# Layer norm, ReLU, masked eight-head attention, projection, second norm, residual

A Trainium2 kernel in raw Bass, and a series of changes to it. Each change is traced through the code, then its result is given.

Each engine runs its own instruction stream, and explicit semaphores order them: a prologue, then batch 0, a loop over the middle batches, and the last batch. One batch is 64 slots; in each slot the tensor engine computes one row block's scores, the vector engine masks and normalises, the scalar engine takes the exponential and evacuates PSUM, and `FILL` places projection, transpose, query/key or value work in between. `PREPARE` lists the work units done ahead for the next batch, and the prologue runs the same list for batch 0. The normalised activations and `w_qkv` are held as high and low fp16 parts whose products are summed in PSUM, in `ps_f`. `ps_s` holds scores, `ps_t` transposed probabilities and `ps_o` the attention output of one chunk of 256 rows.

## The reference

~~~python
import numpy as np
import jax
import jax.numpy as jnp
def _softmax(x, axis=-1):
    return jax.nn.softmax(x, axis=axis)
def _gelu(x):
    return jax.nn.gelu(x, approximate=True)
def _silu(x):
    return jax.nn.silu(x)
def _sigmoid(x):
    return jax.nn.sigmoid(x)
def _layernorm(x, axis=-1, eps=1e-5):
    m = jnp.mean(x, axis=axis, keepdims=True)
    v = jnp.var(x, axis=axis, keepdims=True)
    return (x - m) / jnp.sqrt(v + eps)
def _scatter_add(tgt, idx, src, axis=0):
    return tgt.at[idx].add(src)
def _segment_sum(src, seg, n):
    return jax.ops.segment_sum(src, seg, n)
kernel_name = 'mk_adj_preln_d1_adj_512_03c6d8'
def setup_inputs(seed: int = 0):
    np.random.seed(seed)
    _w = jnp.asarray
    def _rec_inputs():
        import jax
        import jax.numpy as jnp
        _gk = jax.random.key(seed)
        x = 7.34e-05 + 1 * jax.random.normal(jax.random.fold_in(_gk, 1), (16, 1024, 512), jnp.float32)
        _w = (1.0 + jnp.arange(1024, dtype=jnp.float32)) ** -0.5
        _w = _w / _w.mean()
        _pij = jnp.clip(0.015625 * _w[:, None] * _w[None, :], 0.0, 1.0)
        _a = jax.random.uniform(jax.random.fold_in(_gk, 2), (1024, 1024)) < _pij
        _a = jnp.logical_or(_a, jnp.swapaxes(_a, -1, -2))
        _a = jnp.logical_or(_a, jnp.eye(1024, dtype=bool))
        _af = _a.astype(jnp.float32)
        adj = _af
        return x, adj
    x, adj = _rec_inputs()
    def _L0_gnn_setup():
        import jax, jax.numpy as jnp
        import numpy as np
        B, N, D, H = (16, 1025, 512, 8)
        LN_EPS = 1e-05
        def _make_mask(key, n):
            n_proto = n - 1
            adj = jax.random.bernoulli(key, 0.03, (n_proto, n_proto)).astype(jnp.float32)
            adj = jnp.clip(adj + adj.T + jnp.eye(n_proto, dtype=jnp.float32), 0.0, 1.0)
            mask = jnp.zeros((n, n), dtype=jnp.float32)
            mask = mask.at[0, :].set(1.0).at[:, 0].set(1.0)
            mask = mask.at[1:, 1:].set(adj)
            return mask
        key = jax.random.key(seed)
        ks = jax.random.split(key, 7)
        s = 1.0 / np.sqrt(D)
        return {'x': jax.random.normal(ks[0], (B, N, D), dtype=jnp.float32), 'w_qkv': jax.random.uniform(ks[1], (D, 3 * D), dtype=jnp.float32, minval=-s, maxval=s), 'w_proj': jax.random.uniform(ks[2], (D, D), dtype=jnp.float32, minval=-s, maxval=s), 'b_proj': jnp.zeros((D,), dtype=jnp.float32), 'ln_gamma': jnp.ones((D,), dtype=jnp.float32), 'ln_beta': jnp.zeros((D,), dtype=jnp.float32), 'attn_mask': _make_mask(ks[3], N)}
    _L0_gnn_all = _L0_gnn_setup()
    _L0_gnn_in = {k: v for k, v in _L0_gnn_all.items() if k in ('w_qkv', 'w_proj', 'b_proj', 'ln_gamma', 'ln_beta', )}
    del _L0_gnn_all
    return {
        "x": x,
        "adj": adj,
        "L0_gnn_w_qkv": _L0_gnn_in["w_qkv"],
        "L0_gnn_w_proj": _L0_gnn_in["w_proj"],
        "L0_gnn_b_proj": _L0_gnn_in["b_proj"],
        "L0_gnn_ln_gamma": _L0_gnn_in["ln_gamma"],
        "L0_gnn_ln_beta": _L0_gnn_in["ln_beta"],
    }
def reference(x, adj, L0_gnn_w_qkv, L0_gnn_w_proj, L0_gnn_b_proj, L0_gnn_ln_gamma, L0_gnn_ln_beta):
    import jax
    import jax.numpy as jnp
    def _L0_gnn_ref(x, w_qkv, w_proj, b_proj, ln_gamma, ln_beta, attn_mask):
        import jax, jax.numpy as jnp
        import numpy as np
        B, N, D, H = (16, 1025, 512, 8)
        LN_EPS = 1e-05
        def _make_mask(key, n):
            n_proto = n - 1
            adj = jax.random.bernoulli(key, 0.03, (n_proto, n_proto)).astype(jnp.float32)
            adj = jnp.clip(adj + adj.T + jnp.eye(n_proto, dtype=jnp.float32), 0.0, 1.0)
            mask = jnp.zeros((n, n), dtype=jnp.float32)
            mask = mask.at[0, :].set(1.0).at[:, 0].set(1.0)
            mask = mask.at[1:, 1:].set(adj)
            return mask
        b, n, d = x.shape
        hd = d // H
        scale = hd ** (-0.5)
        qkv = (x @ w_qkv).reshape(b, n, 3, H, hd).transpose(2, 0, 3, 1, 4)
        q, k, v = (qkv[0], qkv[1], qkv[2])
        attn = jnp.einsum('bhnd,bhmd->bhnm', q, k) * scale
        attn = jnp.where(attn_mask[None, None] == 0, -jnp.inf, attn)
        attn = jax.nn.softmax(attn, axis=-1)
        o = jnp.einsum('bhnm,bhmd->bhnd', attn, v).transpose(0, 2, 1, 3).reshape(b, n, d)
        o = o @ w_proj + b_proj
        mu = jnp.mean(o, axis=-1, keepdims=True)
        var = jnp.mean(jnp.square(o - mu), axis=-1, keepdims=True)
        ln = (o - mu) * jax.lax.rsqrt(var + LN_EPS) * ln_gamma + ln_beta
        return o + ln
    h = jnp.maximum(_layernorm(x, axis=-1), 0.0)
    x = x + _L0_gnn_ref(h, L0_gnn_w_qkv, L0_gnn_w_proj, L0_gnn_b_proj, L0_gnn_ln_gamma, L0_gnn_ln_beta, adj)
    return x
_drawn_inputs = setup_inputs
def setup_inputs(seed=0):
    import zlib
    import numpy as np
    out = dict(_drawn_inputs(seed))
    spreads = {'L0_gnn_b_proj': (0.0, 0.1), 'L0_gnn_ln_gamma': (1.0, 0.2), 'L0_gnn_ln_beta': (0.0, 0.1)}
    factors = {}
    for name, (base, spread) in spreads.items():
        noise = np.random.default_rng([zlib.crc32(name.encode()), seed]).standard_normal(out[name].shape)
        drawn = base * np.exp(spread * noise) if base else spread * noise
        out[name] = jnp.asarray(drawn.astype(out[name].dtype))
    for name, factor in factors.items():
        out[name] = (out[name] * factor).astype(out[name].dtype)
    return out
~~~

## The kernel

This version passes the check below.

~~~python
from contextlib import ExitStack
import numpy as np
import concourse.bass as bass
from concourse import mybir
P = 128
B, N, D = 16, 1024, 512
HEADS = 8
HD = D // HEADS
TILES = N // P
KT = D // P
PAIRS = HEADS // 2
STEPS = 2 * TILES
CHUNKS = TILES // 2
SLOTS = PAIRS * STEPS
HALF = N // 2
XRING = 4
F32 = mybir.dt.float32
F32R = mybir.dt.float32r
F16 = mybir.dt.float16
BF16 = mybir.dt.bfloat16
I32 = mybir.dt.int32
ALU = mybir.AluOpType
ACT = mybir.ActivationFunctionType
AX_X = mybir.AxisListType.X
RMAX = bass.bass_isa.ReduceOp.max
EPS = 1e-5
ATT_SCALE = float(HD) ** -0.5
MASKED = -1e30
HUGE = 3e38
H_SCALE_LOG2 = 8
W_TOP_LOG2 = 13
MANT = 23
PROJ_AT = (1, 3, 6, 9, 11, 14, 17, 19)
HT_AT = (43, 44, 45, 46, 48, 49, 51, 52)
QK_AT = ((53, 55, 59, 62), (4, 8, 12, 21), (23, 25, 27, 33), (37, 39, 41, 42))
V_AT = ((47, 50, 57, 61), (29, 31, 35, 36))
FILL = {}
for t in range(TILES):
    FILL[PROJ_AT[t]] = ("proj", t)
    FILL[HT_AT[t]] = ("ht", t)
for n, slots in enumerate(QK_AT):
    for i, s in enumerate(slots):
        FILL[s] = ("qk", n, i)
for n, slots in enumerate(V_AT):
    for i, s in enumerate(slots):
        FILL[s] = ("v", n, i)
assert len(FILL) == 2 * TILES + 4 * (len(QK_AT) + len(V_AT))
def for_next(unit):
    return unit[0] == "ht" or unit[0] in ("qk", "v") and unit[1] == 0
PREPARE = [FILL[s] for s in sorted(FILL) if for_next(FILL[s])]
def build(nc, x, adj, w_qkv, w_proj, b_proj, gamma, beta, out):
    x_tiles = x.rearrange("b (t p) d -> (b t) p d", p=P)
    out_tiles = out.rearrange("b (t p) d -> (b t) p d", p=P)
    with ExitStack() as ctx:
        def sb(name, shape, dt):
            return ctx.enter_context(nc.sbuf_tensor(name, shape, dt))
        def psum(name, shape, dt):
            return ctx.enter_context(nc.psum_tensor(name, shape, dt))
        def sem(name):
            return ctx.enter_context(nc.semaphore(name))
        mask = sb("mask", [P, TILES, N], BF16)
        w_hi = sb("w_hi", [P, KT, 3 * D], F16)
        w_lo = sb("w_lo", [P, KT, 3 * D], F16)
        w_out = sb("w_out", [P, KT, D], F32)
        bias_b = sb("bias_b", [P, D], F32)
        gamma_b = sb("gamma_b", [P, D], F32)
        beta_b = sb("beta_b", [P, D], F32)
        ident = sb("ident", [P, P], F32)
        ht_hi = sb("ht_hi", [P, KT, N], F16)
        ht_lo = sb("ht_lo", [P, KT, N], F16)
        q_st = sb("q_st", [P, 2, 2, N], F32R)
        k_st = sb("k_st", [P, 2, 2, N], F32R)
        k_sw = sb("k_sw", [P, 2, 2, N], F32R)
        v = sb("v", [P, 2, TILES, 2 * P], F32)
        probs = sb("probs", [P, 2, N], F32)
        pt = sb("pt", [P, 2, 2, TILES, 2 * P], F32)
        ot = sb("ot", [P, PAIRS, N], F32)
        xt = sb("xt", [P, XRING, D], F32)
        o_t = sb("o_t", [P, 2, D], F32)
        norm_t = sb("norm_t", [P, D], F32)
        neg_max = sb("neg_max", [P, 2], F32)
        row_sum = sb("row_sum", [P, 2], F32)
        inv_sum = sb("inv_sum", [P, 2], F32)
        x_st = sb("x_st", [P, 2, 6], F32)
        x_mv = sb("x_mv", [P, 2, 2], F32)
        x_aff = sb("x_aff", [P, 2, 4], F32)
        o_st = sb("o_st", [P, 2, 6], F32)
        o_mv = sb("o_mv", [P, 2, 2], F32)
        o_aff = sb("o_aff", [P, 2, 2], F32)
        minus_half = sb("minus_half", [P, 1], F32)
        minus_one = sb("minus_one", [P, 1], F32)
        eps = sb("eps", [P, 1], F32)
        w_amax = sb("w_amax", [P, 8], F32)
        w_exp = sb("w_exp", [P, 4], I32)
        w_stage = pt[:].rearrange("p a h t n -> p (a h t n)")[:, 0:KT * 3 * D].rearrange(
            "p (k n) -> p k n", k=KT)
        adj_stage = pt[:].rearrange("p a h t n -> p (a h t n)").rearrange("p (t n) -> p t n", t=TILES)
        w_abs = v[:].rearrange("p a t n -> p (a t n)")[:, 0:3 * D].bitcast(I32)
        ps_s = psum("ps_s", [P, 2, N], F32)
        ps_t = psum("ps_t", [P, 2, 4, P], F32)
        ps_o = psum("ps_o", [P, 2 * P], F32)
        ps_f = psum("ps_f", [P, HALF], F32)
        x_loaded = [sem(f"x_loaded{r}") for r in range(XRING)]
        out_stored = [sem(f"out_stored{r}") for r in range(XRING)]
        k_swapped = [sem(f"k_swapped{i}") for i in range(4)]
        w_loaded = sem("w_loaded")
        adj_loaded = sem("adj_loaded")
        w_out_loaded = sem("w_out_loaded")
        bias_loaded = sem("bias_loaded")
        gamma_loaded = sem("gamma_loaded")
        beta_loaded = sem("beta_loaded")
        zeroed = sem("zeroed")
        ident_ready = sem("ident_ready")
        consts_ready = sem("consts_ready")
        w_prep = sem("w_prep")
        w_max_ready = sem("w_max_ready")
        w_ready = sem("w_ready")
        mask_ready = sem("mask_ready")
        scores_ready = sem("scores_ready")
        masked = sem("masked")
        exp_ready = sem("exp_ready")
        inverted = sem("inverted")
        probs_ready = sem("probs_ready")
        transposed = sem("transposed")
        pt_ready = sem("pt_ready")
        heads_ready = sem("heads_ready")
        ot_ready = sem("ot_ready")
        done = {k: sem(f"{k}_done") for k in ("ht", "qk", "v", "proj")}
        high = {k: sem(f"{k}_high") for k in ("ht", "qk")}
        read = {k: sem(f"{k}_read") for k in ("ht", "qk", "v", "proj")}
        x_stats = sem("x_stats")
        x_moments = sem("x_moments")
        x_var = sem("x_var")
        x_neg = sem("x_neg")
        x_dev = sem("x_dev")
        x_affine = sem("x_affine")
        h_ready = sem("h_ready")
        o_stats = sem("o_stats")
        o_moments = sem("o_moments")
        o_var = sem("o_var")
        o_dev = sem("o_dev")
        o_normed = sem("o_normed")
        x_plus_beta = sem("x_plus_beta")
        x_plus_o = sem("x_plus_o")
        o_gamma = sem("o_gamma")
        out_ready = sem("out_ready")
        carried = sem("carried")
        block = ctx.enter_context(nc.Block())
        def count(unit, b):
            if unit[0] == "proj":
                return (b - 1) * TILES + unit[1] + 1
            if unit[0] == "ht":
                return (b + 1) * TILES + unit[1] + 1
            ahead = 1 if unit[1] == 0 else 0
            if unit[0] == "qk":
                return ((b + ahead) * PAIRS + unit[1]) * 4 + unit[2] + 1
            return ((b + ahead) * 2 + unit[1]) * 4 + unit[2] + 1
        def units_of(b, first, last):
            return {s: u for s, u in FILL.items()
                    if not (first and u[0] == "proj") and not (last and for_next(u))}
        def since(eng, signal, n):
            if isinstance(n, int) and n <= 0:
                return
            eng.wait_ge(signal, n)
        def carry_wait():
            nc.vector.sem_inc(carried, 1)
        def ln_load(b, t):
            if isinstance(b, int) and b == 0:
                return t // XRING + 1
            return 4 * b - 2 + t // XRING + 1
        def res_load(b, t):
            if isinstance(b, int) and b == B - 1:
                return 4 * b + 2 + t // XRING + 1
            return 4 * b + 4 + t // XRING + 1
        def stores(b, t):
            return 2 * b + t // XRING + 1
        def run(engine_loop, batch):
            batch(0, True, False)
            with engine_loop(1, B - 1) as b:
                batch(b, False, False)
            batch(B - 1, False, True)
        @block.sync
        def _(sp):
            def load_ln(b, t):
                r = t % XRING
                if t >= XRING:
                    sp.wait_ge(done["ht"], count(("ht", t - XRING), b - 1))
                elif not (isinstance(b, int) and b <= 1):
                    sp.wait_ge(out_stored[r], 16 * stores(b - 2, t + XRING))
                elif b == 1:
                    sp.wait_ge(done["ht"], count(("ht", t + XRING), -1))
                sp.dma_start(xt[:, r, :], x_tiles[b * TILES + t]).then_inc(x_loaded[r], 16)
            def load_res(b, t):
                r = t % XRING
                if t >= XRING or (isinstance(b, int) and b == B - 1):
                    before = stores(b, t - XRING) if t >= XRING else stores(b - 1, t + XRING)
                    sp.wait_ge(out_stored[r], 16 * before)
                else:
                    sp.wait_ge(done["ht"], count(("ht", t + XRING), b))
                sp.dma_start(xt[:, r, :], x_tiles[b * TILES + t]).then_inc(x_loaded[r], 16)
            def store(b, t):
                r = t % XRING
                sp.wait_ge(out_ready, b * TILES + t + 1)
                sp.dma_start(out_tiles[b * TILES + t], xt[:, r, :]).then_inc(out_stored[r], 16)
            def swap(unit, b):
                _, pair, i = unit
                a = pair % 2
                sp.wait_ge(read["qk"], count(unit, b))
                for side in range(2):
                    to = slice(side * HD, side * HD + HD)
                    fro = slice((1 - side) * HD, (1 - side) * HD + HD)
                    keys = slice(i * HALF, (i + 1) * HALF)
                    sp.dma_start(k_sw[to, a, :, keys].bitcast(F32),
                                 k_st[fro, a, :, keys].bitcast(F32)).then_inc(k_swapped[2 * i + side], 16)
            def batch(b, first, last):
                units = units_of(b, first, last)
                for s in range(SLOTS):
                    unit = units.get(s - 1)
                    if unit and unit[0] == "qk" and unit[2] < 2:
                        swap(unit, b)
                    for t in range(TILES):
                        if not first and s == PROJ_AT[t] + 4:
                            store(b - 1, t)
                    for t in range(TILES):
                        if not first and s == max(0, PROJ_AT[t] - 4):
                            load_res(b - 1, t)
                        if not last and s == HT_AT[t] - 4:
                            load_ln(b + 1, t)
            for t in range(XRING):
                sp.dma_start(xt[:, t, :], x_tiles[t]).then_inc(x_loaded[t], 16)
            for row, tile, signal in ((b_proj, bias_b, bias_loaded), (gamma, gamma_b, gamma_loaded),
                                      (beta, beta_b, beta_loaded)):
                sp.dma_start(tile[:], row.rearrange("(a n) -> a n", a=1).broadcast_to([P, D])).then_inc(signal, 16)
            sp.dma_start(w_stage, w_qkv.rearrange("(k p) n -> p k n", p=P)).then_inc(w_loaded, 16)
            sp.wait_ge(w_ready, 2)
            sp.dma_start(adj_stage, adj.rearrange("(t p) n -> p t n", p=P)).then_inc(adj_loaded, 16)
            for t in range(XRING, TILES):
                load_ln(0, t)
            sp.dma_start(w_out[:], w_proj.rearrange("(k p) n -> p k n", p=P)).then_inc(w_out_loaded, 16)
            for unit in PREPARE:
                if unit[0] == "qk" and unit[2] < 2:
                    swap(unit, -1)
            run(sp.Fori, batch)
            for t in range(TILES):
                load_res(B - 1, t)
                if t >= 1:
                    store(B - 1, t - 1)
            store(B - 1, TILES - 1)
            for r in range(XRING):
                sp.wait_ge(out_stored[r], 16 * stores(B - 1, XRING + r))
        @block.tensor
        def _(pe):
            def scores(b, w, s):
                g = b * SLOTS + w * STEPS + s
                a, h, j = w % 2, s % 2, 2 * (s // 4) + s % 4 // 2
                if s == 0:
                    pe.wait_ge(read["qk"], (b * PAIRS + w) * 4 + 3)
                    for i in range(4):
                        pe.wait_ge(k_swapped[i], 16 * (b * PAIRS + w + 1))
                if s == STEPS // 2:
                    pe.wait_ge(read["qk"], (b * PAIRS + w) * 4 + 4)
                since(pe, exp_ready, g - 1)
                for n in range(2):
                    keys = slice(n * HALF, (n + 1) * HALF)
                    q = q_st[:, a, h, j * P:(j + 1) * P]
                    nc.tensor.matmul(ps_s[:, s % 2, keys], q, k_sw[:, a, h, keys], start=True, stop=False)
                    last = nc.tensor.matmul(ps_s[:, s % 2, keys], q, k_st[:, a, h, keys], start=False, stop=True)
                last.then_inc(scores_ready, 1)
            def transposes(g, parity):
                pe.wait_ge(probs_ready, g + 1)
                for half in range(2):
                    since(pe, pt_ready, 2 * g - 1 + half)
                    for i in range(4):
                        t = half * 4 + i
                        last = nc.tensor.transpose(ps_t[:, half, i, :], probs[:, parity, t * P:(t + 1) * P], ident[:])
                    last.then_inc(transposed, 1)
            def values(b, w, c, part):
                n = (b * PAIRS + w) * CHUNKS + c
                if part == 0:
                    pe.wait_ge(pt_ready, 8 * (n + 1))
                    since(pe, ot_ready, n)
                    if c == 0 and w % 2 == 0:
                        pe.wait_ge(read["v"], (b * 2 + w // 2 + 1) * 4)
                for t in (2 * part, 2 * part + 1):
                    for h in range(2):
                        col = (w % 2) * P + h * HD
                        last = nc.tensor.matmul(ps_o[h * HD:(h + 1) * HD, :], v[:, w // 2, t, col:col + HD],
                                                pt[:, c % 2, h, t, :], start=(t == 0), stop=(t == TILES - 1))
                if part == 3:
                    last.then_inc(heads_ready, 1)
            def split_matmuls(dst, stationary, moving):
                n = 0
                for k in range(KT):
                    for sa, mo in ((0, 1), (1, 0), (0, 0)):
                        last = nc.tensor.matmul(dst, stationary(k, sa), moving(k, mo),
                                                start=(n == 0), stop=(n == 3 * KT - 1))
                        n += 1
                return last
            def do(unit, b, before):
                if before:
                    pe.wait_ge(read[before[0][0]], count(*before))
                kind = unit[0]
                w_, h_ = (w_hi, w_lo), (ht_hi, ht_lo)
                if kind == "proj":
                    t = unit[1]
                    pe.wait_ge(ot_ready, ((b - 1) * PAIRS + PAIRS - 1) * CHUNKS + t // 2 + 1)
                    for k in range(KT):
                        last = nc.tensor.matmul(ps_f[:], ot[:, k, t * P:(t + 1) * P], w_out[:, k, :],
                                                start=(k == 0), stop=(k == KT - 1))
                elif kind == "ht":
                    t = unit[1]
                    pe.wait_ge(h_ready, count(unit, b))
                    for k in range(KT):
                        last = nc.tensor.transpose(ps_f[:, k * P:(k + 1) * P],
                                                   xt[:, t % XRING, k * P:(k + 1) * P], ident[:])
                elif kind == "qk":
                    _, pair, i = unit
                    col = (D if i < 2 else 0) + pair * P
                    rows = slice(i % 2 * HALF, (i % 2 + 1) * HALF)
                    last = split_matmuls(ps_f[:], lambda k, part: w_[part][:, k, col:col + P],
                                         lambda k, part: h_[part][:, k, rows])
                else:
                    _, half, i = unit
                    col = 2 * D + half * 2 * P
                    for e in range(2):
                        rows = slice((2 * i + e) * P, (2 * i + e + 1) * P)
                        last = split_matmuls(ps_f[:, e * 2 * P:(e + 1) * 2 * P],
                                             lambda k, part: h_[part][:, k, rows],
                                             lambda k, part: w_[part][:, k, col:col + 2 * P])
                last.then_inc(done[kind], 1)
            def batch(b, first, last):
                units = units_of(b, first, last)
                before = (PREPARE[-1], b - 1)
                for s in range(SLOTS):
                    g = b * SLOTS + s
                    scores(b, s // STEPS, s % STEPS)
                    if s >= 2 or not first:
                        transposes(g - 2, s % 2)
                    c, part = divmod(s - 6, 4)
                    if c >= 0:
                        values(b, c // CHUNKS, c % CHUNKS, part)
                    elif not first:
                        values(b - 1, PAIRS - 1, CHUNKS + c, part)
                    if s in units:
                        do(units[s], b, before)
                        before = (units[s], b)
            pe.wait_ge(ident_ready, 1)
            before = None
            for unit in PREPARE:
                if unit == next(u for u in PREPARE if u[0] != "ht"):
                    pe.wait_ge(w_ready, 2)
                do(unit, -1, before)
                before = (unit, -1)
            pe.wait_ge(w_out_loaded, 16)
            run(pe.Fori, batch)
            for g in range(B * SLOTS - 2, B * SLOTS):
                transposes(g, g % 2)
            for part in (2, 3):
                values(B - 1, PAIRS - 1, CHUNKS - 2, part)
            for part in range(4):
                values(B - 1, PAIRS - 1, CHUNKS - 1, part)
            before = (("qk", PAIRS - 1, 3), B - 1)
            for t in range(TILES):
                do(("proj", t), B, before)
                before = (("proj", t), B)
        @block.vector
        def _(dve):
            def normalise(g, parity):
                dve.wait_ge(exp_ready, g + 1)
                nc.vector.reciprocal(inv_sum[:, parity:parity + 1], row_sum[:, parity:parity + 1]).then_inc(inverted, 1)
                dve.wait_ge(inverted, g + 1)
                nc.vector.tensor_scalar(probs[:, parity, :], probs[:, parity, :], inv_sum[:, parity:parity + 1],
                                        None, ALU.mult).then_inc(probs_ready, 1)
            def mask_and_max(g, s):
                dve.wait_ge(scores_ready, g + 1)
                carry_wait()
                j = 2 * (s // 4) + s % 4 // 2
                nc.vector.tensor_tensor_reduce(ps_s[:, s % 2, :], ps_s[:, s % 2, :], mask[:, j, :], -ATT_SCALE,
                                               HUGE, ALU.add, ALU.min, neg_max[:, s % 2:s % 2 + 1]).then_inc(masked, 1)
            def take(unit, b):
                kind, n = unit[0], count(unit, b)
                dve.wait_ge(done[kind], n)
                if kind == "proj":
                    t = unit[1]
                    dve.wait_ge(x_plus_o, n)
                    nc.vector.tensor_tensor(o_t[:, t % 2, :], ps_f[:], bias_b[:], ALU.add).then_inc(read[kind], 1)
                    dve.wait_ge(read[kind], n)
                    nc.vector.bn_stats(o_st[:, t % 2, :], o_t[:, t % 2, :]).then_inc(o_stats, 1)
                    dve.wait_ge(o_stats, n)
                    carry_wait()
                    nc.vector.bn_aggr(o_mv[:, t % 2, :], o_st[:, t % 2, :]).then_inc(o_moments, 1)
                elif kind == "ht":
                    rows = slice(unit[1] * P, (unit[1] + 1) * P)
                    dve.wait_ge(high[kind], n)
                    nc.vector.scalar_tensor_tensor(
                        out=ht_lo[:, :, rows], in0=ps_f[:].rearrange("p (k n) -> p k n", k=KT),
                        scalar=2.0 ** H_SCALE_LOG2, in1=ht_hi[:, :, rows], op0=ALU.mult,
                        op1=ALU.subtract).then_inc(read[kind], 1)
                elif kind == "qk":
                    _, pair, i = unit
                    dst = k_st if i < 2 else q_st
                    rows = slice(i % 2 * HALF, (i % 2 + 1) * HALF)
                    dve.wait_ge(high[kind], n)
                    for h in range(2):
                        here = slice(h * HD, (h + 1) * HD)
                        there = slice((1 - h) * HD, (1 - h) * HD + HD)
                        last = nc.vector.scalar_tensor_tensor(
                            out=dst[there, pair % 2, h, rows], in0=ps_f[here, :], scalar=w_exp[here, 2:3].bitcast(F32),
                            in1=dst[here, pair % 2, h, rows].bitcast(F32), op0=ALU.mult, op1=ALU.subtract)
                    last.then_inc(read[kind], 1)
                else:
                    _, half, i = unit
                    nc.vector.tensor_scalar(v[:, half, 2 * i:2 * i + 2, :], ps_f[:].rearrange("p (e n) -> p e n", e=2),
                                            w_exp[:, 2:3].bitcast(F32), None, ALU.mult).then_inc(read[kind], 1)
            def standardise(b, t):
                n = b * TILES + t + 1
                dve.wait_ge(o_dev, n)
                since(dve, out_ready, n - 1)
                nc.vector.tensor_scalar(norm_t[:], o_t[:, t % 2, :], o_mv[:, t % 2, 0:1], o_aff[:, t % 2, 1:2],
                                        ALU.subtract, ALU.mult).then_inc(o_normed, 1)
            def x_statistics(b, t):
                n = b * TILES + t + 1
                dve.wait_ge(x_loaded[t % XRING], 16 * ln_load(b, t))
                since(dve, x_affine, n - 2)
                nc.vector.bn_stats(x_st[:, t % 2, :], xt[:, t % XRING, :]).then_inc(x_stats, 1)
                dve.wait_ge(x_stats, n)
                carry_wait()
                nc.vector.bn_aggr(x_mv[:, t % 2, :], x_st[:, t % 2, :]).then_inc(x_moments, 1)
            def batch(b, first, last):
                units = units_of(b, first, last)
                for s in range(SLOTS):
                    g = b * SLOTS + s
                    if s - 1 in units:
                        take(units[s - 1], b)
                    mask_and_max(g, s % STEPS)
                    if s >= 1 or not first:
                        normalise(g - 1, (s - 1) % 2)
                    for t in range(TILES):
                        if not first and s == PROJ_AT[t] + 2:
                            standardise(b - 1, t)
                        if not last and s == HT_AT[t] - 2:
                            x_statistics(b + 1, t)
            def power_of_two(step):
                nc.vector.tensor_scalar(w_exp[:, 0:1], w_amax[:, 5:6].bitcast(I32), 0x7F800000, None,
                                        ALU.bitwise_and).then_inc(w_prep, 1)
                dve.wait_ge(w_prep, step + 1)
                nc.vector.tensor_scalar(w_exp[:, 3:4], w_exp[:, 0:1], float(40 << MANT), None,
                                        ALU.max).then_inc(w_prep, 1)
                dve.wait_ge(w_prep, step + 2)
                nc.vector.tensor_scalar(w_exp[:, 1:2], w_exp[:, 3:4], -1.0, float((254 + W_TOP_LOG2) << MANT),
                                        ALU.mult, ALU.add).then_inc(w_prep, 1)
                nc.vector.tensor_scalar(w_exp[:, 2:3], w_exp[:, 3:4], float(-((W_TOP_LOG2 + H_SCALE_LOG2) << MANT)),
                                        None, ALU.add).then_inc(w_prep, 1)
                dve.wait_ge(w_prep, step + 4)
            for t in range(2):
                x_statistics(0, t)
            dve.wait_ge(w_loaded, 16)
            for k in range(KT):
                if k:
                    dve.wait_ge(w_prep, 2 * k)
                nc.vector.tensor_scalar(w_abs, w_stage[:, k, :].bitcast(I32), 0x7FFFFFFF, None,
                                        ALU.bitwise_and).then_inc(w_prep, 1)
                dve.wait_ge(w_prep, 2 * k + 1)
                nc.vector.tensor_reduce(w_amax[:, k:k + 1], w_abs.bitcast(F32), AX_X, ALU.max).then_inc(w_prep, 1)
            dve.wait_ge(w_prep, 2 * KT)
            nc.vector.tensor_reduce(w_amax[:, 4:5], w_amax[:, 0:KT], AX_X, ALU.max).then_inc(w_prep, 1)
            dve.wait_ge(w_max_ready, 1)
            power_of_two(2 * KT + 1)
            nc.vector.tensor_scalar(w_hi[:], w_stage, w_exp[:, 1:2].bitcast(F32), None, ALU.mult).then_inc(w_ready, 1)
            dve.wait_ge(w_ready, 1)
            nc.vector.scalar_tensor_tensor(
                out=w_lo[:].rearrange("p k n -> p (k n)"), in0=w_stage.rearrange("p k n -> p (k n)"),
                scalar=w_exp[:, 1:2].bitcast(F32), in1=w_hi[:].rearrange("p k n -> p (k n)"),
                op0=ALU.mult, op1=ALU.subtract).then_inc(w_ready, 1)
            for unit in PREPARE:
                if unit[0] == "ht" and unit[1] + 2 < TILES:
                    x_statistics(0, unit[1] + 2)
                take(unit, -1)
            dve.wait_ge(adj_loaded, 16)
            nc.vector.tensor_scalar(mask[:], adj_stage, 0.0, MASKED, ALU.is_equal, ALU.mult).then_inc(mask_ready, 1)
            dve.wait_ge(mask_ready, 1)
            dve.wait_ge(bias_loaded, 16)
            run(dve.Fori, batch)
            normalise(B * SLOTS - 1, 1)
            for t in range(TILES + 1):
                if t < TILES:
                    if t >= 2:
                        dve.wait_ge(o_normed, (B - 1) * TILES + t - 1)
                    take(("proj", t), B)
                if t:
                    standardise(B - 1, t - 1)
        @block.scalar
        def _(act):
            def high_part(unit, b):
                kind, n = unit[0], count(unit, b)
                act.wait_ge(done[kind], n)
                if kind == "ht":
                    rows = slice(unit[1] * P, (unit[1] + 1) * P)
                    nc.scalar.activation(ht_hi[:, :, rows], ps_f[:].rearrange("p (k n) -> p k n", k=KT),
                                         ACT.Copy, scale=2.0 ** H_SCALE_LOG2).then_inc(high[kind], 1)
                else:
                    _, pair, i = unit
                    dst = k_st if i < 2 else q_st
                    rows = slice(i % 2 * HALF, (i % 2 + 1) * HALF)
                    for h in range(2):
                        here = slice(h * HD, (h + 1) * HD)
                        last = nc.scalar.activation(dst[here, pair % 2, h, rows], ps_f[here, :], ACT.Copy,
                                                    scale=w_exp[here, 2:3].bitcast(F32))
                    last.then_inc(high[kind], 1)
            def copy_transposed(g, s, n):
                if s % 4 == 0:
                    since(act, heads_ready, n - 1)
                h, c, col = s % 2, s // 4 % 2, s % 4 // 2 * P
                for half in range(2):
                    act.wait_ge(transposed, 2 * g + half + 1)
                    nc.scalar.activation(pt[:, c, h, half * 4:half * 4 + 4, col:col + P], ps_t[:, half, :, :],
                                         ACT.Copy).then_inc(pt_ready, 1)
            def copy_heads(b, w, c):
                act.wait_ge(heads_ready, (b * PAIRS + w) * CHUNKS + c + 1)
                nc.scalar.activation(ot[:, w, c * 2 * P:(c + 1) * 2 * P], ps_o[:],
                                     ACT.Copy).then_inc(ot_ready, 1)
            def exponential(g, parity):
                act.wait_ge(masked, g + 1)
                since(act, transposed, 2 * (g - 1))
                nc.scalar.activation(probs[:, parity, :], ps_s[:, parity, :], ACT.Exp,
                                     bias=neg_max[:, parity:parity + 1], scale=-1.0,
                                     accum_out=row_sum[:, parity:parity + 1]).then_inc(exp_ready, 1)
            def relu_norm(b, t):
                act.wait_ge(x_affine, b * TILES + t + 1)
                nc.scalar.activation(xt[:, t % XRING, :], xt[:, t % XRING, :], ACT.Relu,
                                     bias=x_aff[:, t % 2, 3:4], scale=x_aff[:, t % 2, 1:2]).then_inc(h_ready, 1)
            def batch(b, first, last):
                units = units_of(b, first, last)
                for s in range(SLOTS):
                    g = b * SLOTS + s
                    if s - 1 in units and units[s - 1][0] in ("ht", "qk"):
                        high_part(units[s - 1], b)
                    if s % 4 == 2:
                        c = (s - 10) // 4
                        if c >= 0:
                            copy_heads(b, c // CHUNKS, c % CHUNKS)
                        elif not first:
                            copy_heads(b - 1, PAIRS - 1, CHUNKS + c)
                    if s >= 2 or not first:
                        copy_transposed(g - 2, (s - 2) % STEPS, b * (SLOTS // 4) + (s - 2) // 4)
                    exponential(g, s % 2)
                    for t in range(TILES):
                        if not last and s == HT_AT[t] - 1:
                            relu_norm(b + 1, t)
            relu_norm(0, 0)
            for unit in PREPARE:
                if unit[0] == "ht" and unit[1] + 1 < TILES:
                    relu_norm(0, unit[1] + 1)
                if unit[0] != "v":
                    high_part(unit, -1)
            run(act.Fori, batch)
            for g in range(B * SLOTS - 2, B * SLOTS):
                copy_transposed(g, g % STEPS, g // 4)
            for c in (CHUNKS - 2, CHUNKS - 1):
                copy_heads(B - 1, PAIRS - 1, c)
        @block.gpsimd
        def _(pool):
            def x_scale_and_shift(b, t):
                n, a = b * TILES + t + 1, t % 2
                pool.wait_ge(x_moments, n)
                since(pool, h_ready, n - 2)
                nc.gpsimd.tensor_tensor(x_aff[:, a, 0:1], x_mv[:, a, 1:2], eps[:], ALU.add).then_inc(x_var, 1)
                nc.gpsimd.tensor_tensor(x_aff[:, a, 2:3], x_mv[:, a, 0:1], minus_one[:], ALU.mult).then_inc(x_neg, 1)
                pool.wait_ge(x_var, n)
                nc.gpsimd.tensor_tensor(x_aff[:, a, 1:2], x_aff[:, a, 0:1], minus_half[:], ALU.pow).then_inc(x_dev, 1)
                pool.wait_ge(x_neg, n)
                pool.wait_ge(x_dev, n)
                nc.gpsimd.tensor_tensor(x_aff[:, a, 3:4], x_aff[:, a, 2:3], x_aff[:, a, 1:2],
                                        ALU.mult).then_inc(x_affine, 1)
            def add_beta(b, t):
                n, r = b * TILES + t + 1, t % XRING
                pool.wait_ge(x_loaded[r], 16 * res_load(b, t))
                nc.gpsimd.tensor_tensor(xt[:, r, :], xt[:, r, :], beta_b[:], ALU.add).then_inc(x_plus_beta, 1)
            def finish(b, t):
                n, r, a = b * TILES + t + 1, t % XRING, t % 2
                pool.wait_ge(o_moments, n)
                nc.gpsimd.tensor_tensor(o_aff[:, a, 0:1], o_mv[:, a, 1:2], eps[:], ALU.add).then_inc(o_var, 1)
                pool.wait_ge(o_var, n)
                nc.gpsimd.tensor_tensor(o_aff[:, a, 1:2], o_aff[:, a, 0:1], minus_half[:], ALU.pow).then_inc(o_dev, 1)
                pool.wait_ge(x_plus_beta, n)
                nc.gpsimd.tensor_tensor(xt[:, r, :], xt[:, r, :], o_t[:, a, :], ALU.add).then_inc(x_plus_o, 1)
                pool.wait_ge(o_normed, n)
                nc.gpsimd.tensor_tensor(norm_t[:], norm_t[:], gamma_b[:], ALU.mult).then_inc(o_gamma, 1)
                pool.wait_ge(o_gamma, n)
                pool.wait_ge(x_plus_o, n + 2)
                nc.gpsimd.tensor_tensor(xt[:, r, :], xt[:, r, :], norm_t[:], ALU.add).then_inc(out_ready, 1)
            def batch(b, first, last):
                if not first:
                    add_beta(b - 1, 0)
                    for t in range(TILES):
                        if t + 1 < TILES:
                            add_beta(b - 1, t + 1)
                        finish(b - 1, t)
                if not last:
                    for t in range(TILES):
                        x_scale_and_shift(b + 1, t)
            nc.gpsimd.memset(ident[:], 0.0).then_inc(zeroed, 1)
            for tile, value in ((minus_half, -0.5), (minus_one, -1.0), (eps, EPS)):
                nc.gpsimd.memset(tile[:], value).then_inc(consts_ready, 1)
            for a in range(2):
                nc.gpsimd.memset(o_t[:, a, :], 0.0).then_inc(x_plus_o, 1)
            pool.wait_ge(zeroed, 1)
            nc.gpsimd.affine_select(out=ident[:], in_=ident[:], compare_op=ALU.not_equal, fill=1.0, base=0,
                                    pattern=[[-1, P]], channel_multiplier=1).then_inc(ident_ready, 1)
            pool.wait_ge(consts_ready, 3)
            x_scale_and_shift(0, 0)
            x_scale_and_shift(0, 1)
            pool.wait_ge(w_prep, 2 * KT + 1)
            nc.gpsimd.partition_all_reduce(w_amax[:, 5:6], w_amax[:, 4:5], P, RMAX).then_inc(w_max_ready, 1)
            for t in range(2, TILES):
                x_scale_and_shift(0, t)
            pool.wait_ge(beta_loaded, 16)
            pool.wait_ge(gamma_loaded, 16)
            run(pool.Fori, batch)
            add_beta(B - 1, 0)
            for t in range(TILES):
                if t + 1 < TILES:
                    add_beta(B - 1, t + 1)
                finish(B - 1, t)
INPUTS = ("x", "adj", "L0_gnn_w_qkv", "L0_gnn_w_proj", "L0_gnn_b_proj", "L0_gnn_ln_gamma", "L0_gnn_ln_beta")
def kernel(**inputs):
    import concourse.bacc as bacc
    from concourse.bass_utils import run_bass_kernel_spmd
    nc = bacc.Bacc("TRN2", target_bir_lowering=False, num_devices=1)
    arrays, args = {}, []
    for name in INPUTS:
        a = np.ascontiguousarray(inputs[name])
        arrays[f"in_{name}"] = a
        args.append(nc.dram_tensor(f"in_{name}", a.shape, mybir.dt.from_np(a.dtype), kind="ExternalInput").ap())
    args.append(nc.dram_tensor("out", (B, N, D), F32, kind="ExternalOutput").ap())
    build(nc, *args)
    r = run_bass_kernel_spmd(nc, [arrays], core_ids=[0])
    return r.results[0]["out"]
~~~

## The check

Each version is built for the chip and then run in the instruction-level simulator with its race detector on. The run must end, and the outputs must be finite and agree with the reference within bounds. A version can fail by a data race (a PSUM bank conflict among them), a semaphore race, a deadlock, NaN or inf, wrong values, a read of memory that it has not written, or a refusal by the build. The simulator fills memory that was never written with NaN and refuses most reads of bytes that still belong to an earlier tile.

## Change 1, to the kernel above

~~~diff
--- before.py
+++ after.py
@@ -98,7 +98,7 @@
         w_abs = v[:].rearrange("p a t n -> p (a t n)")[:, 0:3 * D].bitcast(I32)
         ps_s = psum("ps_s", [P, 2, N], F32)
         ps_t = psum("ps_t", [P, 2, 4, P], F32)
-        ps_o = psum("ps_o", [P, 2 * P], F32)
+        ps_o = psum("ps_o", [P, 2, 2 * P], F32)
         ps_f = psum("ps_f", [P, HALF], F32)
         x_loaded = [sem(f"x_loaded{r}") for r in range(XRING)]
         out_stored = [sem(f"out_stored{r}") for r in range(XRING)]
@@ -284,7 +284,7 @@
                 for t in (2 * part, 2 * part + 1):
                     for h in range(2):
                         col = (w % 2) * P + h * HD
-                        last = nc.tensor.matmul(ps_o[h * HD:(h + 1) * HD, :], v[:, w // 2, t, col:col + HD],
+                        last = nc.tensor.matmul(ps_o[h * HD:(h + 1) * HD, c % 2, :], v[:, w // 2, t, col:col + HD],
                                                 pt[:, c % 2, h, t, :], start=(t == 0), stop=(t == TILES - 1))
                 if part == 3:
                     last.then_inc(heads_ready, 1)
@@ -517,7 +517,7 @@
                                          ACT.Copy).then_inc(pt_ready, 1)
             def copy_heads(b, w, c):
                 act.wait_ge(heads_ready, (b * PAIRS + w) * CHUNKS + c + 1)
-                nc.scalar.activation(ot[:, w, c * 2 * P:(c + 1) * 2 * P], ps_o[:],
+                nc.scalar.activation(ot[:, w, c * 2 * P:(c + 1) * 2 * P], ps_o[:, c % 2, :],
                                      ACT.Copy).then_inc(ot_ready, 1)
             def exponential(g, parity):
                 act.wait_ge(masked, g + 1)
~~~

The change gives `ps_o` a second half, and `values` writes, and `copy_heads` reads, the half picked by `c % 2`. Two things are to be checked: whether the `ot_ready` wait in `values` keeps a `start=True` matmul off the bank until `copy_heads` has read the other half, and whether the larger `ps_o` and `ps_f` fit in PSUM with every matmul output inside one bank.

`values` numbers chunks `n = (b * PAIRS + w) * CHUNKS + c` and at `part == 0` executes `since(pe, ot_ready, n)`. The copy of chunk n - 1 is the increment that takes `ot_ready` to n, so chunk n's `start=True` matmuls begin after that copy of the other half has ended. In return, `copy_heads` waits for `heads_ready` at n + 1, given by the chunk's last matmul. The Trainium skill's page "PSUM — Partial Sum Buffer" states that matmuls complete in program order and that a first matmul clears written-bits over its whole bank and quadrants. The other half then holds only a finished, copied group, so the two engines alternate on the bank and nothing live is cleared.

`ps_s` takes 8192 bytes per partition, `ps_t` 4096, the new `ps_o` 2 × 256 × 4 = 2048 and `ps_f` 2048. That is 4 + 2 + 1 + 1 = 8 banks of 2048 bytes. One `ps_o` output is 256 columns, 1024 bytes, inside its bank, and writer and reader take `c % 2` from the same `c`, so they name the same half.

Verdict: it passes the check.

Result: the version passed the check.

## Change 2, to the kernel above

~~~diff
--- before.py
+++ after.py
@@ -347,7 +347,7 @@
             pe.wait_ge(ident_ready, 1)
             before = None
             for unit in PREPARE:
-                if unit == next(u for u in PREPARE if u[0] != "ht"):
+                if unit == ("qk", 0, 0):
                     pe.wait_ge(w_ready, 2)
                 do(unit, -1, before)
                 before = (unit, -1)
~~~

The change makes the tensor engine's prologue wait on `w_ready` just before unit `("qk", 0, 0)` instead of before the first unit in `PREPARE` that is not `ht`. Two things are to be checked: whether the writes of `w_hi` and `w_lo` are ordered before every `v` unit that precedes `("qk", 0, 0)`, and whether `high_part` reads `w_exp` only after `power_of_two` has written it.

In `PREPARE` two `v` units stand before `("qk", 0, 0)`: `("v", 0, 0)` after `("ht", 3)` and `("v", 0, 1)` after `("ht", 5)`. `do` makes the first wait for `read["ht"]` at 4. On the vector queue those four takes include `take(("ht", 2), -1)`, issued after `x_statistics(0, 4)`, which waits for `x_loaded[0]` at 16 × 2 = 32. The second load of that ring slot is `load_ln(0, 4)`, which the sync engine issues after `sp.wait_ge(w_ready, 2)`. Both weight writes have therefore completed before `read["ht"]` passes 2. The chain consists of waits and holds for `w_hi` and `w_lo` alike; `("v", 0, 1)` comes later on the tensor queue.

`high_part` reads `w_exp` only for `qk` units, after `act.wait_ge(done[kind], n)`, and the first such increment is from `("qk", 0, 0)`, still behind `pe.wait_ge(w_ready, 2)`. `power_of_two(2 * KT + 1)` starts at `w_prep` 9 and ends by waiting for 13, after all four of its writes and before the `w_hi` write begins. So `w_exp` is complete before `w_ready` leaves 0.

Verdict: it passes the check.

Result: the version passed the check.

## Change 3, to the kernel above

~~~diff
--- before.py
+++ after.py
@@ -547,11 +547,11 @@
                     for t in range(TILES):
                         if not last and s == HT_AT[t] - 1:
                             relu_norm(b + 1, t)
-            relu_norm(0, 0)
+            for t in range(TILES):
+                relu_norm(0, t)
+                high_part(("ht", t), -1)
             for unit in PREPARE:
-                if unit[0] == "ht" and unit[1] + 1 < TILES:
-                    relu_norm(0, unit[1] + 1)
-                if unit[0] != "v":
+                if unit[0] == "qk":
                     high_part(unit, -1)
             run(act.Fori, batch)
             for g in range(B * SLOTS - 2, B * SLOTS):
~~~

The change makes the scalar engine's prologue run `relu_norm` and `high_part` for each tile in turn, then the `qk` units, instead of issuing `relu_norm` one tile ahead. Two things are to be checked: whether the waits on `x_affine`, `h_ready`, `done["ht"]`, `high["ht"]` and `x_loaded` form no cycle in this order, and whether the `high_part` order agrees with the tensor engine's `PREPARE` order.

`relu_norm(0, t)` waits for `x_affine` at t + 1. The pool's `x_scale_and_shift(0, t)` gives it after `x_moments` t + 1 and `h_ready` t - 1, which is the relu of tile t - 2. `x_statistics(0, t)` needs `x_affine` t - 1 and, for t of 4 or more, a reload that waits for `done["ht"]` at t - 3; it precedes `take(("ht", t - 2), -1)` on the vector queue. `high_part(("ht", t), -1)` waits for `done["ht"]` at t + 1, and the tensor engine gives that after `h_ready` t + 1 and the `read` of its previous unit. That previous unit is an earlier `ht` or a `v` that the vector engine takes without the scalar engine. `take(("ht", t), -1)` waits for `high["ht"]` at t + 1, from the same tile's `high_part`. On its queue `x_statistics(0, t)` holds back `take(("ht", t - 2), -1)`, but the `x_affine` it needs is tile t - 2's and its reload needs tile t - 4's transpose, and neither of these needs that take. Every other wait points to an earlier tile or to an earlier step of the same tile, so no cycle closes.

`HT_AT` ends at 52 and `QK_AT[0]` begins at 53, so in `PREPARE` all eight `ht` units precede the four `qk` units. The new loops call `high_part` for `ht` 0 to 7 and then `qk` 0 to 3, the tensor engine's own order with the `v` units left out. `high["ht"]` reaches 8 and `high["qk"]` 4, as `count` expects.

Verdict: it passes the check.

Result: the version passed the check.
